# A change to a kernel

A Trainium2 kernel in raw Bass. Each change is traced through the code before it is run; then its result is given, and at the end why.

## The inputs

From the reference program:

~~~python
kernel_name = 'mk_metaformer_d1_conv_nhwc1024_r4_0f139f'
~~~

The reference program's inputs, by name, type and shape:

~~~text
x: float32 [8, 16, 16, 256]
L0_conv_Wq: float32 [256, 256]
L0_conv_bq: float32 [256]
L0_conv_Wk: float32 [256, 256]
L0_conv_bk: float32 [256]
L0_conv_Wv: float32 [256, 256]
L0_conv_bv: float32 [256]
L0_conv_Wo: float32 [256, 256]
L0_conv_bo: float32 [256]
L0_conv_sigma: float32 [1]
L0_ffn_wg: float32 [256, 8]
L0_ffn_w1: float32 [8, 256, 1024]
L0_ffn_w2: float32 [8, 1024, 256]
~~~

## The kernel

This version passes the check below. Parts that the changes do not touch are left out, as marked.

~~~python
import numpy as np
from contextlib import ExitStack
import concourse.bass as bass
from concourse import mybir
B, HH, WW, D = 8, 16, 16, 256
TB = HH * WW
N = B * TB
P = 128
DC = D // P
NT = N // P
E, F = 8, 1024
CAP = N // E
FC = F // P
EPS_C, EPS_T = 1e-6, 1e-5
COL_TOK, COL_GATE, COL_NMR, COL_RSTD = D, D + 1, D + 2, D + 3
RW = D + 4
NOWHERE = 2 * N
OFF = -1e30
# ... lines 19 to 43 stand in the diff
def wait(eng, sem, value):
    if isinstance(value, int) and value <= 0:
        return
    eng.wait_ge(sem, value)
class Chain:
    def __init__(self, eng, sem, start, steps):
        self.eng, self.sem, self.start, self.steps, self.n = eng, sem, start, steps, 0
    def mark(self, instruction):
        instruction.then_inc(self.sem, 1)
        self.n += 1
    def done(self, instruction=None):
        if instruction is not None:
            self.mark(instruction)
# ... lines 57 to 64 stand in the diff
        def sb(name, shape, dt=f32):
            return ctx.enter_context(nc.sbuf_tensor(name, shape, dt))
        def bank(name):
# ... lines 68 to 84 stand in the diff
        wg_sb = sb("wg_sb", [P, DC, E])
        sigma_sb = sb("sigma_sb", [P, 1])
        decay = sb("decay", [P, 2])
        mask_row, mask_col = sb("mask_row", [P, P]), sb("mask_col", [P, 2 * TB])
        a_sb = sb("a_sb", [P, DC, D])
        woT = sb("woT", [P, DC, D])
        mT = sb("mT", [P, DC, D])
# ... lines 92 to 98 stand in the diff
        xn = sb("xn", [P, 2, D])
        xb = [sb(f"xb{j}", [P, 2, D]) for j in range(2)]
        xT = [sb(f"xT{j}", [P, DC, TB]) for j in range(2)]
        qT = [sb(f"qT{j}", [P, DC, TB]) for j in range(2)]
        v_sb = sb("v_sb", [P, 2, D])
# ... lines 104 to 109 left out
        row = [sb(f"row{j}", [P, 2, RW]) for j in range(2)]
# ... lines 111 to 114 left out
        lmax, shifted, lexp = sb("lmax", [P, 2]), sb("shifted", [P, 2, E]), sb("lexp", [P, 2, E])
        ranked, rmax = sb("ranked", [P, 2, E]), sb("rmax", [P, 2])
        chosen = sb("chosen", [P, 2, E], bf16)
        both = sb("both", [P, E], bf16)
        before = [sb(f"before{j}", [P, E], bf16) for j in range(2)]
        gsum = sb("gsum", [P, 2])
# ... lines 121 to 132 stand in the diff
        def halves(j):
            return banks[j][:, :].rearrange("p (a b) -> p a b", a=2)
# ... lines 135 to 147 stand in the diff
        y_sent = [sem(f"y_sent{j}") for j in range(2)]
        slots_empty, empty_ready = sem("slots_empty"), sem("empty_ready")
        tables = sem("tables")
        setup_step = sem("setup_step")
        fold_a, fold_wo, fold_m, fold_b = sem("fold_a"), sem("fold_wo"), sem("fold_m"), sem("fold_b")
        a_ready, wo_ready, m_ready, b_ready = sem("a_ready"), sem("wo_ready"), sem("m_ready"), sem("b_ready")
        var_ready, rstd_ready, nmr_ready = sem("var_ready"), sem("rstd_ready"), sem("nmr_ready")
        xn_ready, xb_ready = sem("xn_ready"), sem("xb_ready")
        xT_made, xT_ready = sem("xT_made"), sem("xT_ready")
# ... lines 157 to 161 left out
        o_made, x2_ready = sem("o_made"), sem("x2_ready")
        var2_ready, rstd2_ready, xn2_ready = sem("var2_ready"), sem("rstd2_ready"), sem("xn2_ready")
        x2T_made, x2T_ready = sem("x2T_made"), sem("x2T_ready")
        logit_made, shifted_ready, lexp_ready = sem("logit_made"), sem("shifted_ready"), sem("lexp_ready")
# ... lines 166 to 174 stand in the diff
        block = ctx.enter_context(nc.Block())
        x_view = x.rearrange("b h w d -> (b h w) d").rearrange("(t p) d -> p t d", p=P)
        out_rows = out.rearrange("b h w d -> (b h w) d")
        out_view = out_rows.rearrange("(t p) d -> p t d", p=P)
        slots_view = slots.rearrange("(t p) r -> p t r", p=P)
        w1_view = w1.rearrange("e (c p) f -> e p c f", p=P)
        w2_view = w2.rearrange("e (c p) d -> e p c d", p=P)
        def matrix(w):
            return w.rearrange("(c p) d -> p c d", p=P)
        def pairs(eng, first, last, body):
            assert (last - first) % 2 == 1
            with eng.Fori(0, (last - first + 1) // 2) as turn:
                for step in range(2):
                    n = first + step
                    body(turn + n // 2, n % 2)
        def peeled(n, body, **how):
# ... lines 191 to 224 stand in the diff
            pool.wait_ge(token_ready, 1)
            nc.gpsimd.memset(empty[:, COL_TOK:COL_TOK + 1].bitcast(i32), NOWHERE).then_inc(empty_ready, 1)
            for g, (a, b) in enumerate(((0, 4), (4, NT))):
# ... lines 228 to 234 stand in the diff
                    nc.gpsimd.indirect_dma_start(
                        slots, bass.IndirectOffsetOnAxis(ap=slot[j][:, t:t + 1].bitcast(u32), axis=0),
# ... lines 237 to 253 stand in the diff
            for j in range(2):
                pool.wait_ge(x2_stored[j], 16 * (B // 2))
            def scatter_y(k, j):
                wait_apart(pool, y_ready[j], k + 1, pool_passed)
                for c in range(2):
# ... lines 259 to 265 stand in the diff
            for d in range(DC):
# ... lines 267 to 279 stand in the diff
            step.then_inc(fold_b, 1)
            def transpose_x(k, j):
                i = 2 * k + j
                pe.wait_ge(xn_ready, i + 1)
                wait(pe, xT_ready, i)
# ... lines 285 to 287 left out
                step.then_inc(xT_made, 1)
            def query(k, j):
                i = 2 * k + j
                pe.wait_ge(xT_ready, i + 1)
                wait(pe, q_ready, 2 * i)
# ... lines 293 to 296 left out
            def batch(k, j, before_it=True, next_one=True):
# ... lines 298 to 300 left out
                wait(pe, top_ready, i)
# ... lines 302 to 305 left out
                wait(pe, v_ready, i)
# ... lines 307 to 317 left out
                wait(pe, pT_ready, i)
# ... lines 319 to 322 left out
                if before_it:
                    logits(i - 1)
                pe.wait_ge(pT_ready, i + 1)
                pe.wait_ge(v_ready, i + 1)
                wait(pe, x2_ready, i)
# ... lines 328 to 346 stand in the diff
                step.then_inc(logit_made, 1)
            def counts(i, j):
                pe.wait_ge(chosen_ready, i + 1)
                nc.tensor.matmul(ps_count[:, 0, :], upper[:, :], chosen[:, 0, :], start=True, stop=False)
                nc.tensor.matmul(ps_count[:, 0, :], ones[:, :], before[j][:, :], start=False, stop=True)
                nc.tensor.matmul(ps_count[:, 1, :], upper[:, :], chosen[:, 1, :], start=True, stop=False)
                nc.tensor.matmul(ps_count[:, 1, :], ones[:, :], chosen[:, 0, :], start=False, stop=False)
                nc.tensor.matmul(ps_count[:, 1, :], ones[:, :], before[j][:, :], start=False, stop=True).then_inc(count_made, 1)
            peeled(0, transpose_x)
            pe.wait_ge(wo_ready, 1)
            for d in range(DC):
                for m in range(DC):
                    step = nc.tensor.matmul(ps_v[:, d, :], wv_sb[:, m, d * P:(d + 1) * P], woT[:, m, :], start=m == 0, stop=m == DC - 1)
            step.then_inc(fold_m, 1)
            for m in range(DC):
                step = nc.tensor.matmul(banks[5][:, 0:D], bv_wide[:, m, :], woT[:, m, :], start=m == 0, stop=m == DC - 1)
            step.then_inc(fold_b, 1)
            pe.wait_ge(a_ready, 1)
            peeled(0, query)
            pe.wait_ge(m_ready, 1)
            pe.wait_ge(b_ready, 1)
            peeled(0, batch, before_it=False)
            pairs(pe, 1, B - 2, batch)
            peeled(B - 1, batch, next_one=False)
            transpose_x2(B - 1)
            logits(B - 1)
            counts(B - 1, (B - 1) % 2)
# ... lines 374 to 403 stand in the diff
                if two_on:
                    gather_T(k + 1, j)
                expert_out(k, j)
            peeled(0, gather_T)
            peeled(1, gather_T)
# ... lines 409 to 427 stand in the diff
            nc.scalar.activation(woT[:, :, :], ps_s, ACT.Copy).then_inc(wo_ready, 1)
# ... lines 429 to 434 stand in the diff
                for d in range(DC):
# ... lines 436 to 441 stand in the diff
                    nc.scalar.activation(e_row[:, t, :], s_row[:, t, :], ACT.Exp, bias=ntop[:, 2 + t:3 + t], accum_out=esum[:, 2 + t:3 + t]).then_inc(e_ready, 1)
                if before_it:
                    transposed_x2(i - 1)
                act.wait_ge(v_made, i + 1)
                wait(act, o_made, i)
                nc.scalar.activation(v_sb[:, :, :], ps_v, ACT.Copy).then_inc(v_ready, 1)
# ... lines 448 to 450 left out
                nc.scalar.activation(pT[:, :, :], ps_pT, ACT.Copy).then_inc(pT_ready, 1)
                if before_it:
# ... lines 453 to 483 stand in the diff
            pairs(act, 0, E - 3, expert)
            peeled(E - 2, expert, two_on=False)
        @block.vector
        def _(dve):
            setup = Chain(dve, setup_step, 0, None)
# ... lines 489 to 492 left out
            def first_norm(a, b):
                for i in range(a, b):
                    if i % 4 == 0:
                        dve.wait_ge(x_in[i // 4], 16)
                    setup.mark(nc.vector.bn_stats(stats[:, i, :], x_sb[:, i, :]))
                setup.done()
                for i in range(a, b):
                    setup.mark(nc.vector.bn_aggr(mean_var[:, i, :], stats[:, i, :]))
                setup.done()
                nc.vector.tensor_scalar(var_eps[:, a:b], mean_var[:, a:b, 1], EPS_C, None, ALU.add).then_inc(var_ready, 1)
            def first_norm_offsets(g, a, b):
# ... lines 504 to 538 stand in the diff
            first_norm(4, NT)
            first_norm_offsets(1, 4, NT)
            dve.wait_ge(nmr_ready, 2)
            def maxima(k, j):
                i = 2 * k + j
                chain = Chain(dve, attn_step, 8 * i, 5)
# ... lines 545 to 553 left out
                nc.vector.tensor_scalar(ntop[:, :], top[:, :], -1.0, None, ALU.mult).then_inc(top_ready, 1)
            def probabilities(k, j):
                i = 2 * k + j
                chain = Chain(dve, attn_step, 8 * i + 4, 3)
                dve.wait_ge(e_ready, 4 * i + 4)
                chain.done(nc.vector.reciprocal(einv[:, :], esum[:, :]))
                wait(dve, pT_made, i)
# ... lines 561 to 563 left out
                own = [prob[:, t, t * P:(t + 1) * P] for t in range(2)]
                nc.vector.scalar_tensor_tensor(own[0], e_row[:, 0, :], einv[:, 2:3], own[0], ALU.mult, ALU.add).then_inc(attn_step, 1)
                nc.vector.scalar_tensor_tensor(own[1], e_row[:, 1, :], einv[:, 3:4], own[1], ALU.mult, ALU.add).then_inc(prob_ready, 1)
            def residual(k, j):
                i = 2 * k + j
# ... lines 569 to 576 stand in the diff
                    chain.mark(nc.vector.bn_stats(stats2[:, t, :], row[j][:, t, 0:D]))
                chain.done()
                dve.sem_inc(dve_passed, 1)
                for t in range(2):
                    chain.mark(nc.vector.bn_aggr(mean_var2[:, t, :], stats2[:, t, :]))
                chain.done()
                nc.vector.tensor_scalar(var_eps2[:, :], mean_var2[:, :, 1], EPS_T, None, ALU.add).then_inc(var2_ready, 1)
            def normalised(k, j):
                i = 2 * k + j
# ... lines 586 to 592 stand in the diff
                step.then_inc(xn2_ready, 1)
            def wide(a):
# ... lines 595 to 613 stand in the diff
                chain = Chain(dve, place_step, 6 * i, 6)
                dve.wait_ge(lexp_ready, i + 1)
                chain.mark(nc.vector.tensor_reduce(gsum[:, :], lexp[:, :, :], axis=AX.X, op=ALU.add))
                dve.wait_ge(count_made, i + 1)
# ... lines 618 to 621 left out
                chain.done(nc.vector.scalar_tensor_tensor(place[:, :], rmax[:, :], -float(CAP), loc[:, :], ALU.mult, ALU.add))
                nc.vector.scalar_tensor_tensor(slot[j][:, :], place[:, :], float(CAP * E - 1), over[:, :], ALU.add, ALU.add).then_inc(slot_ready, 1)
                chain.close()
            def batch(k, j, before_it=True, next_one=True):
# ... lines 626 to 633 stand in the diff
                if next_one:
                    transposed_x(*((k, 1) if j == 0 else (k + 1, 0)))
                probabilities(k, j)
# ... lines 637 to 651 stand in the diff
                                                   sl[:, bass.ds(r, 1), COL_NMR:COL_NMR + 1], ALU.mult, ALU.add)
# ... lines 653 to 659 stand in the diff
                    r = 4 * k + 2 * j + t
# ... lines 661 to 675 stand in the diff
    import concourse.bacc as bacc
# ... lines 677 to 684 stand in the diff
    slots = nc.dram_tensor("slots", [N, RW], mybir.dt.float32, kind="Internal").ap()
    out = nc.dram_tensor("out_0", [B, HH, WW, D], mybir.dt.float32, kind="ExternalOutput").ap()
    build(nc, *args, slots, out)
    r = run_bass_kernel_spmd(nc, [arrays], core_ids=[0])
    return r.results[0]["out_0"]
~~~

## The check

Each version is built for the chip and then run in the instruction-level simulator with its race detector on. The run must end, and the outputs must be finite and agree with the reference within bounds. A version can fail by a data race, a semaphore race, a deadlock, NaN or inf, wrong values, a read of memory that it has not written, or a refusal by the build. The simulator fills memory that was never written with NaN and refuses most reads of bytes that still belong to an earlier tile.

## Change 1, to the kernel above

~~~diff
--- before.py
+++ after.py
@@ -19,25 +19,18 @@
 def shape_constants():
     p = np.arange(P)
     k = np.arange(P)
+    kk = np.arange(TB)
     same_row = (p[:, None] // WW) == (k[None, :] // WW)
-    dist_row = np.where(same_row, (p[:, None] % WW - k[None, :] % WW) ** 2, 0).astype(np.float32)
-    off_row = np.where(same_row, 0.0, OFF).astype(np.float32)
-    kk = np.arange(TB)
-    dist_col, off_col = [], []
-    for t in range(TB // P):
-        q = t * P + p
-        same_col = (q[:, None] % WW) == (kk[None, :] % WW)
-        dist_col.append(np.where(same_col, (q[:, None] // WW - kk[None, :] // WW) ** 2, 0))
-        off_col.append(np.where(same_col, 0.0, OFF))
-    dist_col = np.concatenate(dist_col, 1).astype(np.float32)
-    off_col = np.concatenate(off_col, 1).astype(np.float32)
+    dist_row = np.where(same_row, (p[:, None] % WW - k[None, :] % WW) ** 2, 0)
+    same_col = (p[:, None] % WW) == (kk[None, :] % WW)
+    dist_col = [np.where(same_col, ((t * P + p[:, None]) // WW - kk[None, :] // WW) ** 2, 0) for t in range(TB // P)]
+    upper = k[:, None] <= k[None, :]
+    rank = np.tile(E - np.arange(E), (P, 2))
+    table = np.concatenate([upper, dist_row, ~same_row, *dist_col, ~same_col, rank], 1).astype(np.float16)
     ident = np.eye(P, dtype=np.float32)
-    upper = (k[:, None] <= k[None, :]).astype(np.float32)
-    rank = np.tile(E - np.arange(E), (P, 2)).astype(np.float32)
-    f = np.concatenate([ident, upper, dist_row, off_row, dist_col, off_col, rank], 1)
     token = (np.arange(NT)[None, :] * P + p[:, None]).astype(np.int32)
-    return np.ascontiguousarray(f), np.ascontiguousarray(token)
-CONST_W = 4 * P + 4 * TB + 2 * E
+    return np.ascontiguousarray(table), ident, np.ascontiguousarray(token)
+TABLE_W = 3 * P + 3 * TB + 2 * E
 def wait_apart(eng, sem, value, passed):
     wait(eng, sem, value)
     eng.sem_inc(passed, 1)
@@ -57,8 +50,8 @@
         self.eng.wait_ge(self.sem, self.start + self.n)
     def close(self):
         assert self.n == self.steps, (self.n, self.steps)
-def build(nc, x, Wq, bq, Wk, bk, Wv, bv, Wo, bo, sigma, wg, w1, w2, consts, tokens, slots, out):
-    f32, bf16, i32, u32 = mybir.dt.float32, mybir.dt.bfloat16, mybir.dt.int32, mybir.dt.uint32
+def build(nc, x, Wq, bq, Wk, bk, Wv, bv, Wo, bo, sigma, wg, w1, w2, tables_in, eye, tokens, slots, out):
+    f32, f32r, f16, bf16, i32, u32 = mybir.dt.float32, mybir.dt.float32r, mybir.dt.float16, mybir.dt.bfloat16, mybir.dt.int32, mybir.dt.uint32
     ALU, ACT, AX = mybir.AluOpType, mybir.ActivationFunctionType, mybir.AxisListType
     ctx = ExitStack()
     with ctx:
@@ -68,17 +61,17 @@
             return ctx.enter_context(nc.psum_tensor(name, [P, 512], f32))
         def sem(name):
             return ctx.enter_context(nc.semaphore(name))
-        const = sb("const", [P, CONST_W])
-        ident = const[:, 0:P]
-        upper_f = const[:, P:2 * P]
-        dist_row, off_row = const[:, 2 * P:3 * P], const[:, 3 * P:4 * P]
-        c0 = 4 * P
-        dist_col, off_col = const[:, c0:c0 + 2 * TB], const[:, c0 + 2 * TB:c0 + 4 * TB]
-        rank = const[:, c0 + 4 * TB:c0 + 4 * TB + 2 * E]
+        table = sb("table", [P, TABLE_W], f16)
+        upper_in, dist_row, far_row = (table[:, n * P:(n + 1) * P] for n in range(3))
+        dist_col, far_col = table[:, 3 * P:3 * P + 2 * TB], table[:, 3 * P + 2 * TB:3 * P + 3 * TB]
+        rank = table[:, 3 * P + 3 * TB:TABLE_W].rearrange("p (a b) -> p a b", a=2)
+        ident_sb = sb("ident", [P, P])
+        ident = ident_sb[:, :]
         token = sb("token", [P, NT], i32)
         upper = sb("upper", [P, P], bf16)
         ones = sb("ones", [P, P], bf16)
-        wq_sb, wk_sb, wv_sb, wo_sb = (sb(n, [P, DC, D]) for n in ("wq_sb", "wk_sb", "wv_sb", "wo_sb"))
+        w1_in_sb, w2_in_sb = sb("w1_in_sb", [P, DC, F]), sb("w2_in_sb", [P, FC, D])
+        wq_sb, wk_sb, wv_sb, wo_sb = (w2_in_sb[:, DC * n:DC * (n + 1), :] for n in range(4))
         bq_sb, bv_sb = sb("bq_sb", [P, DC]), sb("bv_sb", [P, DC])
         bv_wide = sb("bv_wide", [P, DC, P])
         bo_sb = sb("bo_sb", [P, D])
@@ -92,7 +85,9 @@
         qbias = sb("qbias", [P, DC])
         obias = sb("obias", [P, D])
         minus_half = sb("minus_half", [P, NT])
-        x_sb = sb("x_sb", [P, NT, D])
+        sl_sb = sb("sl", [P, NT * RW])
+        sl = sl_sb[:, :].rearrange("p (t r) -> p t r", t=NT)
+        x_sb = sl_sb[:, 0:NT * D].rearrange("p (t d) -> p t d", t=NT)
         stats = sb("stats", [P, NT, 6])
         mean_var = sb("mean_var", [P, NT, 2])
         var_eps, rstd, nmr = sb("var_eps", [P, NT]), sb("rstd", [P, NT]), sb("nmr", [P, NT])
@@ -121,12 +116,11 @@
         counted, loc, over, place = sb("counted", [P, 2, E]), sb("loc", [P, 2]), sb("over", [P, 2]), sb("place", [P, 2])
         slot = [sb(f"slot{j}", [P, 2], i32) for j in range(2)]
         empty = sb("empty", [P, RW])
-        sl = sb("sl", [P, NT, RW])
         xs = [sb(f"xs{j}", [P, 2, D]) for j in range(2)]
-        xgT = [sb(f"xgT{j}", [P, DC, CAP]) for j in range(2)]
-        w1_sb = [sb(f"w1_sb{j}", [P, DC, F]) for j in range(2)]
-        w2_sb = [sb(f"w2_sb{j}", [P, FC, D]) for j in range(2)]
-        hT = [sb(f"hT{j}", [P, FC, CAP]) for j in range(2)]
+        xg_high, xg_low = ([sb(f"xg_{n}{j}", [P, DC, CAP], f32r) for j in range(2)] for n in ("high", "low"))
+        w1_high, w1_low = ([sb(f"w1_{n}{j}", [P, DC, F], f32r) for j in range(2)] for n in ("high", "low"))
+        w2_high, w2_low = ([sb(f"w2_{n}{j}", [P, FC, D], f32r) for j in range(2)] for n in ("high", "low"))
+        h_high, h_low = ([sb(f"h_{n}{j}", [P, FC, CAP], f32r) for j in range(2)] for n in ("high", "low"))
         y = [sb(f"y{j}", [P, 2, D]) for j in range(2)]
         goal = [sb(f"goal{j}", [P, 2], i32) for j in range(2)]
         banks = [bank(f"bank{j}") for j in range(8)]
@@ -135,13 +129,14 @@
         ps_xT, ps_q, ps_s, ps_v, ps_pT, ps_o, ps_x2T = (halves(j) for j in range(7))
         ps_logit = banks[7][:, 0:2 * E].rearrange("p (a b) -> p a b", a=2)
         ps_count = banks[7][:, 2 * E:4 * E].rearrange("p (a b) -> p a b", a=2)
-        ps_h = [halves(0), halves(1)]
+        ps_h = [halves(n) for n in range(FC // 2)]
         ps_gT = halves(6)
         ps_y = [halves(4), halves(5)]
-        const_in, weights_in, small_in = sem("const_in"), sem("weights_in"), sem("small_in")
+        const_in, eye_in, weights_in, small_in = sem("const_in"), sem("eye_in"), sem("weights_in"), sem("small_in")
         x_in = [sem(f"x_in{j}") for j in range(4)]
-        w1_in = [sem(f"w1_in{j}") for j in range(2)]
-        w2_in = [sem(f"w2_in{j}") for j in range(2)]
+        w1_in, w2_in = sem("w1_in"), sem("w2_in")
+        w1_high_ready, w1_split, w2_high_ready, w2_split = (sem(n) for n in ("w1_high_ready", "w1_split", "w2_high_ready", "w2_split"))
+        row_free, y_free = sem("row_free"), sem("y_free")
         slots_in = [sem(f"slots_in{j}") for j in range(2)]
         x2_stored = [sem(f"x2_stored{j}") for j in range(2)]
         row_sent = [sem(f"row_sent{j}") for j in range(2)]
@@ -166,9 +161,9 @@
         chosen_ready, count_made, slot_ready = sem("chosen_ready"), sem("count_made"), sem("slot_ready")
         token_ready = sem("token_ready")
         attn_step, norm_step = sem("attn_step"), sem("norm_step")
-        choose_step, place_step = sem("choose_step"), sem("place_step")
+        choose_step, place_step, total_step = sem("choose_step"), sem("place_step"), sem("total_step")
         xs_ready, gT_made, gT_ready = sem("xs_ready"), sem("gT_made"), sem("gT_ready")
-        h_made, h_ready = sem("h_made"), sem("h_ready")
+        xg_split, h_made, h_high_ready, h_split = sem("xg_split"), sem("h_made"), sem("h_high_ready"), sem("h_split")
         y_made, y_ready = sem("y_made"), [sem(f"y_ready{j}") for j in range(2)]
         goal_ready = sem("goal_ready")
         pool_passed, dve_passed = sem("pool_passed"), sem("dve_passed")
@@ -191,34 +186,55 @@
             body(n // 2, n % 2, **how)
         @block.sync
         def _(sp):
-            for g in range(4):
+            sp.dma_start(x_sb[:, 0:4, :], x_view[:, 0:4, :]).then_inc(x_in[0], 16)
+            sp.dma_start(wk_sb, matrix(Wk)).then_inc(weights_in, 16)
+            sp.dma_start(wv_sb, matrix(Wv)).then_inc(weights_in, 16)
+            for g in range(1, 4):
                 sp.dma_start(x_sb[:, 4 * g:4 * g + 4, :], x_view[:, 4 * g:4 * g + 4, :]).then_inc(x_in[g], 16)
+            sp.sem_inc(row_free, 4)
+            sp.wait_ge(xT_made, 1)
             sp.wait_ge(empty_ready, 1)
             sp.dma_start(slots_view, empty[:, None, :].to_broadcast([P, NT, RW])).then_inc(slots_empty, 16)
-            for e in range(2):
-                sp.dma_start(w1_sb[e][:, :, :], w1_view[e]).then_inc(w1_in[e], 16)
-                sp.dma_start(w2_sb[e][:, :, :], w2_view[e]).then_inc(w2_in[e], 16)
+            sp.dma_start(w1_in_sb[:, :, :], w1_view[0]).then_inc(w1_in, 16)
+            sp.wait_ge(fold_m, 1)
+            sp.dma_start(w2_in_sb[:, :, :], w2_view[0]).then_inc(w2_in, 16)
             def store_x2(k, j):
                 sp.wait_ge(x2_ready, 2 * k + j + 1)
                 sp.dma_start(out_view[:, bass.ds(4 * k + 2 * j, 2), :], row[j][:, :, 0:D]).then_inc(x2_stored[j], 16)
-            pairs(sp, 0, B - 1, store_x2)
-            for j in range(2):
-                sp.wait_ge(row_sent[j], 32 * (B // 2))
+                sp.wait_ge(x2_stored[j], 16 * (k + 1))
+                sp.sem_inc(row_free, 1)
+                sp.wait_ge(row_sent[j], 32 * (k + 1))
+                sp.sem_inc(row_free, 1)
+            peeled(0, store_x2)
+            sp.wait_ge(w1_split, 1)
+            sp.dma_start(w1_in_sb[:, :, :], w1_view[1]).then_inc(w1_in, 16)
+            sp.wait_ge(w2_split, 1)
+            sp.dma_start(w2_in_sb[:, :, :], w2_view[1]).then_inc(w2_in, 16)
+            pairs(sp, 1, B - 2, store_x2)
+            peeled(B - 1, store_x2)
             def load_slots(k, j):
                 wait(sp, slots_in[j], 16 * k)
                 sp.dma_start(sl[:, bass.ds(4 * k + 2 * j, 2), :], slots_view[:, bass.ds(4 * k + 2 * j, 2), :]).then_inc(slots_in[j], 16)
             peeled(0, load_slots)
             peeled(1, load_slots)
+            sp.wait_ge(w1_split, 2)
+            sp.dma_start(w1_in_sb[:, :, :], w1_view[2]).then_inc(w1_in, 16)
             pairs(sp, 2, E - 1, load_slots)
-            def load_weights(k, j):
-                sp.wait_ge(h_made, (FC // 2) * (2 * k + j - 1))
-                sp.dma_start(w1_sb[j][:, :, :], w1_view[2 * k + j]).then_inc(w1_in[j], 16)
-                sp.wait_ge(y_made, 2 * k + j - 1)
-                sp.dma_start(w2_sb[j][:, :, :], w2_view[2 * k + j]).then_inc(w2_in[j], 16)
-            pairs(sp, 2, E - 1, load_weights)
+            sp.sem_inc(y_free, 2)
+            def load_weights(k, j, w1_too=True):
+                e = 2 * k + j
+                sp.wait_ge(w2_split, e)
+                sp.dma_start(w2_in_sb[:, :, :], w2_view[e]).then_inc(w2_in, 16)
+                if w1_too:
+                    sp.wait_ge(w1_split, e + 1)
+                    sp.dma_start(w1_in_sb[:, :, :], w1_view[e + 1]).then_inc(w1_in, 16)
+                sp.wait_ge(y_sent[j], 32 * k)
+                sp.sem_inc(y_free, 1)
+            pairs(sp, 2, E - 3, load_weights)
+            peeled(E - 2, load_weights)
+            peeled(E - 1, load_weights, w1_too=False)
             for j in range(2):
                 sp.wait_ge(y_sent[j], 32 * (E // 2))
-                sp.wait_ge(x2_stored[j], 16 * (B // 2))
         @block.gpsimd
         def _(pool):
             nc.gpsimd.memset(empty[:, :], 0.0).then_inc(token_ready, 1)
@@ -228,7 +244,6 @@
                 pool.wait_ge(var_ready, g + 1)
                 nc.gpsimd.tensor_tensor(rstd[:, a:b], var_eps[:, a:b], minus_half[:, a:b], ALU.pow).then_inc(rstd_ready, 1)
             pool.wait_ge(b_ready, 1)
-            pool.wait_ge(slots_empty, 16)
             def scatter_rows(k, j):
                 wait_apart(pool, slot_ready, 2 * k + j + 1, pool_passed)
                 for t in range(2):
@@ -237,17 +252,21 @@
                         row[j][:, t, :], None, bounds_check=N - 1, oob_is_err=False).then_inc(row_sent[j], 16)
             def batch(k, j, before_it=True):
                 i = 2 * k + j
-                wait(pool, x2_ready, i - 1)
                 nc.gpsimd.tensor_tensor(xb[j][:, :, :], x_sb[:, bass.ds(4 * k + 2 * j, 2), :],
                                         obias[:, None, :].to_broadcast([P, 2, D]), ALU.add).then_inc(xb_ready, 1)
-                if before_it:
-                    if j == 1:
-                        scatter_rows(k, 0)
-                    else:
-                        scatter_rows(k - 1, 1)
                 pool.wait_ge(var2_ready, i + 1)
                 nc.gpsimd.tensor_tensor(row[j][:, :, COL_RSTD], var_eps2[:, :], minus_half[:, 0:2], ALU.pow).then_inc(rstd2_ready, 1)
+                if before_it:
+                    scatter_rows(*((k, 0) if j == 1 else (k - 1, 1)))
+            def split_w2(n, j):
+                pool.wait_ge(w2_high_ready, n + 1)
+                for part in range(2):
+                    half = slice(part * FC // 2, (part + 1) * FC // 2)
+                    step = nc.gpsimd.tensor_tensor(w2_low[j][:, half, :], w2_in_sb[:, half, :], w2_high[j][:, half, :].bitcast(f32), ALU.subtract)
+                step.then_inc(w2_split, 1)
             peeled(0, batch, before_it=False)
+            split_w2(0, 0)
+            pool.wait_ge(slots_empty, 16)
             pairs(pool, 1, B - 2, batch)
             peeled(B - 1, batch)
             scatter_rows(B // 2 - 1, 1)
@@ -259,7 +278,12 @@
                     nc.gpsimd.indirect_dma_start(
                         out_rows, bass.IndirectOffsetOnAxis(ap=goal[j][:, c:c + 1].bitcast(u32), axis=0),
                         y[j][:, c, :], None, bounds_check=N - 1, oob_is_err=False).then_inc(y_sent[j], 16)
-            pairs(pool, 0, E - 1, scatter_y)
+            def expert(k, j):
+                split_w2(2 * k + j + 1, 1 - j)
+                scatter_y(k, j)
+            pairs(pool, 0, E - 3, expert)
+            peeled(E - 2, expert)
+            peeled(E - 1, scatter_y)
         @block.tensor
         def _(pe):
             pe.wait_ge(weights_in, 64)
@@ -267,13 +291,12 @@
                 for c in range(DC):
                     step = nc.tensor.matmul(ps_q[:, d, :], wq_sb[:, c, d * P:(d + 1) * P], wk_sb[:, c, :], start=c == 0, stop=c == DC - 1)
             step.then_inc(fold_a, 1)
-            pe.wait_ge(const_in, 32)
+            pe.wait_ge(eye_in, 16)
             for c in range(DC):
                 for m in range(DC):
                     step = nc.tensor.transpose(ps_s[:, m, c * P:(c + 1) * P], wo_sb[:, c, m * P:(m + 1) * P], ident)
             step.then_inc(fold_wo, 1)
             pe.wait_ge(small_in, 80)
-            pe.wait_ge(tables, 1)
             for d in range(DC):
                 for c in range(DC):
                     step = nc.tensor.matmul(banks[7][:, 4 * E + d:4 * E + d + 1], wk_sb[:, c, d * P:(d + 1) * P], bq_sb[:, c:c + 1], start=c == 0, stop=c == DC - 1)
@@ -328,19 +351,17 @@
                 for t in range(2):
                     for c in range(2):
                         step = nc.tensor.matmul(ps_o[:, t, :], pT[:, c, t * P:(t + 1) * P], v_sb[:, c, :], start=c == 0, stop=c == 1)
+                    if t == 0 and before_it:
+                        counts(i - 1, 1 - j)
                 step.then_inc(o_made, 1)
-                if before_it:
-                    counts(i - 1, 1 - j)
             def transpose_x2(i):
                 pe.wait_ge(xn2_ready, i + 1)
-                wait(pe, x2T_ready, i)
                 for t in range(2):
                     for c in range(DC):
                         step = nc.tensor.transpose(ps_x2T[:, c, t * P:(t + 1) * P], xn2[:, t, c * P:(c + 1) * P], ident)
                 step.then_inc(x2T_made, 1)
             def logits(i):
                 pe.wait_ge(x2T_ready, i + 1)
-                wait(pe, slot_ready, i)
                 for t in range(2):
                     for c in range(DC):
                         step = nc.tensor.matmul(ps_logit[:, t, :], x2T[:, c, t * P:(t + 1) * P], wg_sb[:, c, :], start=c == 0, stop=c == DC - 1)
@@ -374,30 +395,37 @@
             def gather_T(k, j):
                 e = 2 * k + j
                 pe.wait_ge(xs_ready, e + 1)
-                wait(pe, gT_ready, e)
+                wait(pe, xg_split, e)
                 for t in range(2):
                     for c in range(DC):
                         step = nc.tensor.transpose(ps_gT[:, c, t * P:(t + 1) * P], xs[j][:, t, c * P:(c + 1) * P], ident)
                 step.then_inc(gT_made, 1)
+            def three_passes(out_ap, stationary, moving, start, stop):
+                (a_high, a_low), (b_high, b_low) = stationary, moving
+                nc.tensor.matmul(out_ap, a_high, b_high, start=start, stop=False)
+                nc.tensor.matmul(out_ap, a_high, b_low, start=False, stop=False)
+                return nc.tensor.matmul(out_ap, a_low, b_high, start=False, stop=stop)
             def hidden(k, j):
                 e = 2 * k + j
-                pe.wait_ge(w1_in[j], 16 * (k + 1))
-                pe.wait_ge(gT_ready, e + 1)
+                pe.wait_ge(w1_split, e + 1)
+                pe.wait_ge(xg_split, e + 1)
                 for q in range(FC // 2):
-                    wait(pe, h_ready, (FC // 2) * e + q - 1)
+                    wait(pe, h_split, (FC // 2) * (e - 1) + q + 1)
                     for u in range(2):
-                        f = 2 * q + u
+                        f = slice((2 * q + u) * P, (2 * q + u + 1) * P)
                         for c in range(DC):
-                            step = nc.tensor.matmul(ps_h[q % 2][:, u, :], w1_sb[j][:, c, f * P:(f + 1) * P], xgT[j][:, c, :], start=c == 0, stop=c == DC - 1)
+                            step = three_passes(ps_h[q][:, u, :], (w1_high[j][:, c, f], w1_low[j][:, c, f]),
+                                                (xg_high[j][:, c, :], xg_low[j][:, c, :]), c == 0, c == DC - 1)
                     step.then_inc(h_made, 1)
             def expert_out(k, j):
                 e = 2 * k + j
-                pe.wait_ge(w2_in[j], 16 * (k + 1))
-                pe.wait_ge(h_ready, (FC // 2) * (e + 1))
-                wait(pe, y_ready[j], k)
-                for t in range(2):
+                pe.wait_ge(w2_split, e + 1)
+                pe.wait_ge(h_split, (FC // 2) * (e + 1))
+                for t in range(2):
+                    own = slice(t * P, (t + 1) * P)
                     for f in range(FC):
-                        step = nc.tensor.matmul(ps_y[j][:, t, :], hT[j][:, f, t * P:(t + 1) * P], w2_sb[j][:, f, :], start=f == 0, stop=f == FC - 1)
+                        step = three_passes(ps_y[j][:, t, :], (h_high[j][:, f, own], h_low[j][:, f, own]),
+                                            (w2_high[j][:, f, :], w2_low[j][:, f, :]), f == 0, f == FC - 1)
                 step.then_inc(y_made, 1)
             def expert(k, j, two_on=True):
                 hidden(*((k, 1) if j == 0 else (k + 1, 0)))
@@ -409,19 +437,31 @@
             peeled(0, hidden)
             pairs(pe, 0, E - 3, expert)
             peeled(E - 2, expert, two_on=False)
+            pe.wait_ge(y_ready[1], E // 2 - 1)
             peeled(E - 1, expert_out)
         @block.scalar
         def _(act):
-            for dst, src in ((wq_sb, Wq), (wk_sb, Wk), (wo_sb, Wo), (wv_sb, Wv)):
-                act.dma_start(dst[:, :, :], matrix(src)).then_inc(weights_in, 16)
-            act.dma_start(const[:, :], consts).then_inc(const_in, 16)
-            act.dma_start(token[:, :], tokens).then_inc(const_in, 16)
+            act.dma_start(wq_sb, matrix(Wq)).then_inc(weights_in, 16)
+            act.dma_start(ident_sb[:, :], eye).then_inc(eye_in, 16)
+            act.dma_start(wo_sb, matrix(Wo)).then_inc(weights_in, 16)
             with nc.allow_non_contiguous_dma(reason="bias columns of 128"):
                 act.dma_start(bq_sb[:, :], bq.rearrange("(c p) -> p c", p=P)).then_inc(small_in, 16)
                 act.dma_start(bv_sb[:, :], bv.rearrange("(c p) -> p c", p=P)).then_inc(small_in, 16)
             act.dma_start(sigma_sb[:, :], sigma[None, :].to_broadcast([P, 1])).then_inc(small_in, 16)
             act.dma_start(bo_sb[:, :], bo[None, :].to_broadcast([P, D])).then_inc(small_in, 16)
             act.dma_start(wg_sb[:, :, :], wg.rearrange("(c p) e -> p c e", p=P)).then_inc(small_in, 16)
+            act.dma_start(table[:, :], tables_in).then_inc(const_in, 16)
+            act.dma_start(token[:, :], tokens).then_inc(const_in, 16)
+            def normalised_x(k, j):
+                i = 2 * k + j
+                wait(act, xT_made, i)
+                for t in range(2):
+                    r = 4 * k + 2 * j + t
+                    step = nc.scalar.activation(xn[:, t, :], x_sb[:, bass.ds(r, 1), :], ACT.Identity,
+                                                scale=rstd[:, bass.ds(r, 1)], bias=nmr[:, bass.ds(r, 1)])
+                step.then_inc(xn_ready, 1)
+            act.wait_ge(nmr_ready, 1)
+            peeled(0, normalised_x)
             act.wait_ge(fold_a, 1)
             nc.scalar.activation(a_sb[:, :, :], ps_q, ACT.Copy).then_inc(a_ready, 1)
             act.wait_ge(fold_wo, 1)
@@ -429,6 +469,7 @@
             act.wait_ge(fold_m, 1)
             nc.scalar.activation(mT[:, :, :], ps_v, ACT.Copy).then_inc(m_ready, 1)
             act.wait_ge(b_ready, 1)
+            act.wait_ge(nmr_ready, 2)
             def query(k, j):
                 i = 2 * k + j
                 act.wait_ge(q_made, i + 1)
@@ -436,6 +477,8 @@
                     nc.scalar.activation(qT[j][:, d, :], ps_q[:, d, :], ACT.Identity, bias=qbias[:, d:d + 1]).then_inc(q_ready, 1)
             def batch(k, j, before_it=True, next_one=True):
                 i = 2 * k + j
+                if next_one:
+                    normalised_x(*((k, 1) if j == 0 else (k + 1, 0)))
                 act.wait_ge(top_ready, i + 1)
                 for t in range(2):
                     nc.scalar.activation(e_col[:, t, :], s_col[:, t, :], ACT.Exp, bias=ntop[:, t:t + 1], accum_out=esum[:, t:t + 1]).then_inc(e_ready, 1)
@@ -453,31 +496,46 @@
                     gate_exp(i - 1)
             def transposed_x2(i):
                 act.wait_ge(x2T_made, i + 1)
-                wait(act, logit_made, i)
                 nc.scalar.activation(x2T[:, :, :], ps_x2T, ACT.Copy).then_inc(x2T_ready, 1)
             def gate_exp(i):
                 act.wait_ge(shifted_ready, i + 1)
                 nc.scalar.activation(lexp[:, :, :], shifted[:, :, :], ACT.Exp).then_inc(lexp_ready, 1)
+            def split_w(high, loaded, raw, ready, n, j):
+                act.wait_ge(loaded, 16 * (n + 1))
+                parts = raw.shape[1] // 2
+                for part in range(2):
+                    half = slice(part * parts, (part + 1) * parts)
+                    step = nc.scalar.activation(high[j][:, half, :], raw[:, half, :], ACT.Copy)
+                step.then_inc(ready, 1)
+            def split_w1(n, j):
+                split_w(w1_high, w1_in, w1_in_sb, w1_high_ready, n, j)
+            def split_w2(n, j):
+                split_w(w2_high, w2_in, w2_in_sb, w2_high_ready, n, j)
             peeled(0, query)
             peeled(0, batch, before_it=False)
+            split_w1(0, 0)
+            split_w2(0, 0)
             pairs(act, 1, B - 2, batch)
             peeled(B - 1, batch, next_one=False)
             transposed_x2(B - 1)
             gate_exp(B - 1)
             def gathered_T(k, j):
                 act.wait_ge(gT_made, 2 * k + j + 1)
-                wait(act, h_made, (FC // 2) * (2 * k + j - 1))
-                nc.scalar.activation(xgT[j][:, :, :], ps_gT, ACT.Copy).then_inc(gT_ready, 1)
-            def hidden(k, j):
-                e = 2 * k + j
-                wait(act, y_made, e - 1)
+                nc.scalar.activation(xg_high[j][:, :, :], ps_gT, ACT.Copy).then_inc(gT_ready, 1)
+            def hidden(k, j, w2_next=None):
+                e = 2 * k + j
                 for q in range(FC // 2):
                     act.wait_ge(h_made, (FC // 2) * e + q + 1)
-                    nc.scalar.activation(hT[j][:, 2 * q:2 * q + 2, :], ps_h[q % 2], ACT.Relu).then_inc(h_ready, 1)
+                    nc.scalar.activation(h_high[j][:, 2 * q:2 * q + 2, :], ps_h[q], ACT.Relu).then_inc(h_high_ready, 1)
+                    if q == 1 and w2_next:
+                        split_w2(*w2_next)
             def expert(k, j, two_on=True):
-                hidden(*((k, 1) if j == 0 else (k + 1, 0)))
+                e = 2 * k + j
+                hidden(*((k, 1) if j == 0 else (k + 1, 0)), w2_next=(e + 1, 1 - j))
                 if two_on:
                     gathered_T(k + 1, j)
+                    split_w1(e + 2, j)
+            split_w1(1, 1)
             peeled(0, gathered_T)
             peeled(1, gathered_T)
             peeled(0, hidden)
@@ -504,35 +562,28 @@
                 dve.wait_ge(rstd_ready, g + 1)
                 nc.vector.scalar_tensor_tensor(nmr[:, a:b], mean_var[:, a:b, 0], -1.0, rstd[:, a:b], ALU.mult, ALU.mult).then_inc(nmr_ready, 1)
             first_norm(0, 4)
+            first_norm_offsets(0, 0, 4)
             dve.wait_ge(small_in, 80)
             for c in range(DC):
                 setup.mark(nc.vector.tensor_scalar(bv_wide[:, c, :], bv_wide[:, c, :], bv_sb[:, c:c + 1], None, ALU.mult))
             dve.wait_ge(const_in, 32)
-            nc.vector.tensor_copy(upper[:, :], upper_f).then_inc(tables, 1)
+            setup.mark(nc.vector.tensor_scalar(mask_row[:, :], far_row, OFF, None, ALU.mult))
+            for t in range(2):
+                setup.mark(nc.vector.tensor_scalar(mask_col[:, t * TB:(t + 1) * TB], far_col, OFF, None, ALU.mult))
+            setup.mark(nc.vector.tensor_copy(upper[:, :], upper_in))
             setup.done(nc.vector.tensor_tensor(decay[:, 0:1], sigma_sb[:, :], sigma_sb[:, :], ALU.mult))
             setup.done(nc.vector.reciprocal(decay[:, 1:2], decay[:, 0:1]))
             setup.done(nc.vector.tensor_scalar(decay[:, 0:1], decay[:, 1:2], -0.5, None, ALU.mult))
-            setup.mark(nc.vector.scalar_tensor_tensor(mask_row[:, :], dist_row, decay[:, 0:1], off_row, ALU.mult, ALU.add))
-            setup.mark(nc.vector.scalar_tensor_tensor(mask_col[:, :], dist_col, decay[:, 0:1], off_col, ALU.mult, ALU.add))
-            first_norm_offsets(0, 0, 4)
+            setup.mark(nc.vector.scalar_tensor_tensor(mask_row[:, :], dist_row, decay[:, 0:1], mask_row[:, :], ALU.mult, ALU.add))
+            setup.mark(nc.vector.scalar_tensor_tensor(mask_col[:, :], dist_col, decay[:, 0:1], mask_col[:, :], ALU.mult, ALU.add))
             dve.wait_ge(fold_b, 1)
-            setup.mark(nc.vector.tensor_copy(qbias[:, :], banks[7][:, 4 * E:4 * E + DC]))
-            def normalised_x(k, j):
-                i = 2 * k + j
-                wait(dve, xT_made, i)
-                for t in range(2):
-                    r = 4 * k + 2 * j + t
-                    step = nc.vector.tensor_scalar(xn[:, t, :], x_sb[:, bass.ds(r, 1), :], rstd[:, bass.ds(r, 1)],
-                                                   nmr[:, bass.ds(r, 1)], ALU.mult, ALU.add)
-                step.then_inc(xn_ready, 1)
+            nc.vector.tensor_copy(qbias[:, :], banks[7][:, 4 * E:4 * E + DC]).then_inc(tables, 1)
             def transposed_x(k, j):
                 i = 2 * k + j
                 dve.wait_ge(xT_made, i + 1)
                 wait(dve, v_made, i - 1)
                 wait(dve, s_made, i - 1)
                 nc.vector.tensor_copy(xT[j][:, :, :], ps_xT).then_inc(xT_ready, 1)
-            dve.wait_ge(nmr_ready, 1)
-            peeled(0, normalised_x)
             peeled(0, transposed_x)
             dve.wait_ge(fold_b, 2)
             nc.vector.scalar_tensor_tensor(obias[:, :], banks[5][:, 0:D], 2.0, bo_sb[:, :], ALU.mult, ALU.add).then_inc(b_ready, 1)
@@ -569,8 +620,7 @@
                 chain = Chain(dve, norm_step, 5 * i, 4)
                 dve.wait_ge(o_made, i + 1)
                 dve.wait_ge(xb_ready, i + 1)
-                wait(dve, x2_stored[j], 16 * k)
-                wait(dve, row_sent[j], 32 * k)
+                dve.wait_ge(row_free, 2 * i + 2)
                 nc.vector.tensor_tensor(row[j][:, :, 0:D], ps_o, xb[j][:, :, :], ALU.add).then_inc(x2_ready, 1)
                 dve.wait_ge(x2_ready, i + 1)
                 for t in range(2):
@@ -586,7 +636,6 @@
                 chain = Chain(dve, norm_step, 5 * i + 4, 1)
                 dve.wait_ge(rstd2_ready, i + 1)
                 chain.done(nc.vector.scalar_tensor_tensor(row[j][:, :, COL_NMR], mean_var2[:, :, 0], -1.0, row[j][:, :, COL_RSTD], ALU.mult, ALU.mult))
-                wait(dve, x2T_made, i)
                 for t in range(2):
                     step = nc.vector.tensor_scalar(xn2[:, t, :], row[j][:, t, 0:D], row[j][:, t, COL_RSTD:COL_RSTD + 1],
                                                    row[j][:, t, COL_NMR:COL_NMR + 1], ALU.mult, ALU.add)
@@ -595,19 +644,21 @@
                 return a.unsqueeze(2).to_broadcast([P, 2, E])
             def choose(k, j):
                 i = 2 * k + j
-                chain = Chain(dve, choose_step, 6 * i, 6)
+                chain = Chain(dve, choose_step, 4 * i, 4)
                 dve.wait_ge(logit_made, i + 1)
                 chain.done(nc.vector.tensor_reduce(lmax[:, :], ps_logit, axis=AX.X, op=ALU.max))
                 nc.vector.tensor_tensor(shifted[:, :, :], ps_logit, wide(lmax[:, :]), ALU.subtract).then_inc(shifted_ready, 1)
                 dve.wait_ge(shifted_ready, i + 1)
-                chain.done(nc.vector.scalar_tensor_tensor(ranked[:, :, :], shifted[:, :, :], 0.0, rank.rearrange("p (a b) -> p a b", a=2), ALU.is_equal, ALU.mult))
+                chain.done(nc.vector.scalar_tensor_tensor(ranked[:, :, :], shifted[:, :, :], 0.0, rank, ALU.is_equal, ALU.mult))
                 chain.done(nc.vector.tensor_reduce(rmax[:, :], ranked[:, :, :], axis=AX.X, op=ALU.max))
-                nc.vector.tensor_tensor(chosen[:, :, :], rank.rearrange("p (a b) -> p a b", a=2), wide(rmax[:, :]), ALU.is_equal).then_inc(chosen_ready, 1)
-                wait(dve, count_made, i)
-                dve.wait_ge(chosen_ready, i + 1)
+                nc.vector.tensor_tensor(chosen[:, :, :], rank, wide(rmax[:, :]), ALU.is_equal).then_inc(chosen_ready, 1)
+                chain.mark(nc.vector.tensor_copy(row[j][:, :, COL_TOK].bitcast(i32), token[:, bass.ds(4 * k + 2 * j, 2)]))
+                chain.close()
+            def running_totals(k, j):
+                i = 2 * k + j
+                chain = Chain(dve, total_step, 2 * i, 2)
                 chain.done(nc.vector.tensor_tensor(both[:, :], chosen[:, 0, :], chosen[:, 1, :], ALU.add))
-                chain.done(nc.vector.tensor_tensor(before[1 - j][:, :], before[j][:, :], both[:, :], ALU.add))
-                chain.mark(nc.vector.tensor_copy(row[j][:, :, COL_TOK].bitcast(i32), token[:, bass.ds(4 * k + 2 * j, 2)]))
+                chain.mark(nc.vector.tensor_tensor(before[1 - j][:, :], before[j][:, :], both[:, :], ALU.add))
                 chain.close()
             def place_rows(k, j):
                 i = 2 * k + j
@@ -626,8 +677,6 @@
                 kb, jb = (k, 0) if j == 1 else (k - 1, 1)
                 if before_it:
                     residual(kb, jb)
-                if next_one:
-                    normalised_x(*((k, 1) if j == 0 else (k + 1, 0)))
                 maxima(k, j)
                 if before_it:
                     normalised(kb, jb)
@@ -637,15 +686,10 @@
                 if before_it:
                     choose(kb, jb)
                     place_rows(kb, jb)
-            peeled(0, batch, before_it=False)
-            pairs(dve, 1, B - 2, batch)
-            peeled(B - 1, batch, next_one=False)
-            for part in (residual, normalised, choose, place_rows):
-                peeled(B - 1, part)
+                    running_totals(kb, jb)
             def gathered(k, j):
                 e = 2 * k + j
                 dve.wait_ge(slots_in[j], 16 * (k + 1))
-                wait(dve, gT_made, e - 1)
                 for t in range(2):
                     r = 4 * k + 2 * j + t
                     step = nc.vector.tensor_scalar(xs[j][:, t, :], sl[:, bass.ds(r, 1), 0:D], sl[:, bass.ds(r, 1), COL_RSTD:COL_RSTD + 1],
@@ -653,7 +697,7 @@
                 step.then_inc(xs_ready, 1)
             def output_rows(k, j):
                 e = 2 * k + j
-                wait(dve, y_sent[j], 32 * k)
+                dve.wait_ge(y_free, e + 1)
                 nc.vector.tensor_copy(goal[j][:, :], sl[:, bass.ds(4 * k + 2 * j, 2), COL_TOK].bitcast(i32)).then_inc(goal_ready, 1)
                 dve.wait_ge(y_made, e + 1)
                 for t in range(2):
@@ -661,15 +705,43 @@
                     step = nc.vector.scalar_tensor_tensor(y[j][:, t, :], ps_y[j][:, t, :], sl[:, bass.ds(r, 1), COL_GATE:COL_GATE + 1],
                                                           sl[:, bass.ds(r, 1), 0:D], ALU.mult, ALU.add)
                 step.then_inc(y_ready[j], 1)
+            def split_w1(n, j):
+                dve.wait_ge(w1_high_ready, n + 1)
+                for c in range(DC):
+                    step = nc.vector.tensor_tensor(w1_low[j][:, c, :], w1_in_sb[:, c, :], w1_high[j][:, c, :].bitcast(f32), ALU.subtract)
+                step.then_inc(w1_split, 1)
+            def gathered_low(k, j):
+                dve.wait_ge(gT_ready, 2 * k + j + 1)
+                nc.vector.tensor_tensor(xg_low[j][:, :, :], ps_gT, xg_high[j][:, :, :].bitcast(f32), ALU.subtract).then_inc(xg_split, 1)
+            def hidden_low(k, j):
+                e = 2 * k + j
+                for q in range(FC // 2):
+                    dve.wait_ge(h_high_ready, (FC // 2) * e + q + 1)
+                    nc.vector.scalar_tensor_tensor(h_low[j][:, 2 * q:2 * q + 2, :], ps_h[q], 0.0,
+                                                   h_high[j][:, 2 * q:2 * q + 2, :].bitcast(f32), ALU.max, ALU.subtract).then_inc(h_split, 1)
             def expert(k, j, two_on=True):
                 if two_on:
                     gathered(k + 1, j)
+                hidden_low(*((k, 1) if j == 0 else (k + 1, 0)))
+                if two_on:
+                    gathered_low(k + 1, j)
+                    split_w1(2 * k + j + 2, j)
                 output_rows(k, j)
-            peeled(0, gathered)
-            peeled(1, gathered)
+            peeled(0, batch, before_it=False)
+            split_w1(0, 0)
+            pairs(dve, 1, B - 2, batch)
+            peeled(B - 1, batch, next_one=False)
+            for part in (residual, normalised, choose, place_rows):
+                peeled(B - 1, part)
+            split_w1(1, 1)
+            for n in range(2):
+                peeled(n, gathered)
+            for n in range(2):
+                peeled(n, gathered_low)
+            peeled(0, hidden_low)
             pairs(dve, 0, E - 3, expert)
             peeled(E - 2, expert, two_on=False)
-            peeled(E - 1, expert, two_on=False)
+            peeled(E - 1, output_rows)
 _INS = ["x", "L0_conv_Wq", "L0_conv_bq", "L0_conv_Wk", "L0_conv_bk", "L0_conv_Wv", "L0_conv_bv", "L0_conv_Wo",
         "L0_conv_bo", "L0_conv_sigma", "L0_ffn_wg", "L0_ffn_w1", "L0_ffn_w2"]
 def kernel(**inputs):
@@ -677,8 +749,8 @@
     from concourse.bass_utils import run_bass_kernel_spmd
     nc = bacc.Bacc("TRN2", target_bir_lowering=False, num_devices=1)
     arrays, args = {}, []
-    table, token = shape_constants()
-    for name, a in [(n, inputs[n]) for n in _INS] + [("consts", table), ("tokens", token)]:
+    table, ident, token = shape_constants()
+    for name, a in [(n, inputs[n]) for n in _INS] + [("tables", table), ("eye", ident), ("tokens", token)]:
         a = np.ascontiguousarray(a)
         arrays[f"in_{name}"] = a
         args.append(nc.dram_tensor(f"in_{name}", a.shape, mybir.dt.from_np(a.dtype), kind="ExternalInput").ap())
~~~

### Trace

1. The hunks, in order:
- Constants become an fp16 `table`, a separate `ident` and `token`; `TABLE_W` replaces `CONST_W`.
- `build` takes `tables_in, eye`. `wq_sb` to `wo_sb` become views of `w2_in_sb`, and `x_sb` a view of `sl_sb`.
- The f32r pairs `xg_*`, `w1_*`, `w2_*`, `h_*` are added.
- `ps_h` now covers banks 0 to 3.
- sync: loads reordered, one staging buffer per weight, forwarded frees.
- gpsimd: `split_w2` added, `scatter_rows` moved.
- tensor: `eye_in` replaces `const_in`; `pe.wait_ge(tables, 1)` is removed; `counts` moves inside the output loop; several waits go; three-pass matmuls arrive.
- scalar: DMAs reordered, `normalised_x` arrives, splits added.
- vector: `first_norm_offsets(0, 0, 4)` moves up, masks are made in two steps, `tables` moves to the `qbias` copy, `running_totals` is separated, low parts added.
- host: three constant arrays are passed.

2. Table layout. `upper`, `dist_row` and `~same_row` take 3P = 384 columns, two `dist_col` blocks 512, `~same_col` 256 and `rank` 16. That is 1168 = `TABLE_W`, and the slices match. One `~same_col` serves both t because 128 is a multiple of `WW`. The largest value, 225, is exact in fp16. `far_row` times `OFF` goes into an fp32 tile. The in-place additions follow three `setup.done` calls, which wait for the mask writes. Closed.

3. Does `w2_in_sb` get overwritten while the projections still use it? The load follows `sp.wait_ge(fold_m, 1)`. The Wq, Wk and Wo reads precede the `wv_sb` matmuls on the tensor queue, and the Trainium skill says matmuls start and complete in program order. `bv_wide` and `woT`, read after `fold_m`, are separate tiles. Closed.

4. Do `sl` loads overwrite `x_sb` too early? `load_slots` follows `store_x2(B - 1)`, which waits `row_sent[j]` at 32·4 = 128. The other parity is met in the preceding store. The last `scatter_rows` waits `slot_ready` 8, which vector raises after `residual(B - 1)` has waited `xb_ready` 8, and the last `normalised_x` precedes the attention chain feeding that row. Closed.

5. `row_free`: it starts at 4, and each store adds 2. `residual(i)` needs 2i + 2: 2 and 4 for i = 0, 1; 6 for i = 2, after store 0; 16 for i = 7, after stores 0 to 5. The scatter of row i − 2 sits in gpsimd `batch(i-1)`, needing only `var2_ready` i and `slot_ready` i − 1. Both come before vector reaches `residual(i)`. No cycle.

6. The removed `pe.wait_ge(tables, 1)`. In the old vector stream, `tables` rose on the `upper` copy, behind the two writes
`setup.mark(nc.vector.tensor_scalar(bv_wide[:, c, :], bv_wide[:, c, :], bv_sb[:, c:c + 1], None, ALU.mult))`.
So the old wait stood between those writes and the tensor engine's reads of `bv_wide`, as well as of `upper`. Does another wait now do this? The read is
`step = nc.tensor.matmul(banks[5][:, 0:D], bv_wide[:, m, :], woT[:, m, :], ...)`.

7. The tensor engine's waits before that read, in order:
- `weights_in` 64, `eye_in` 16 and `small_in` 80 are all DMA completions. `small_in` says `bv_sb` landed, not that it was multiplied into `bv_wide`.
- `transpose_x` for i = 0 waits `xn_ready` 1; `wait(pe, xT_ready, 0)` emits nothing. Lines 285 to 287, left out, have room for the two loops and the transpose; no wait is printed there.
- `pe.wait_ge(wo_ready, 1)` comes from scalar.

8. What do `xn_ready` 1 and `wo_ready` 1 imply about vector? Scalar's `normalised_x` follows `act.wait_ge(nmr_ready, 1)`. `nmr_ready` 1 now rises in `first_norm_offsets(0, 0, 4)`, placed directly after `first_norm(0, 4)` and before `dve.wait_ge(small_in, 80)` and the `bv_wide` loop. In the old order, those offsets came after the masks, so even `xn_ready` stood behind `bv_wide`. The two moves together remove both paths. `wo_ready` adds only `fold_a` and `fold_wo`, both raised by the tensor engine.

9. Could the new `tables` increment help? It is on the `qbias` copy behind `dve.wait_ge(fold_b, 1)`, and no printed line waits on `tables` any longer. `a_ready`, `m_ready` and `b_ready` are waited for only after the `bv_wide` matmul. `fold_b` runs from tensor to vector and says nothing the other way. So vector's two writes and the tensor read of the same bytes have no ordering. On a fast tensor queue the read takes the unmultiplied contents; on a slow one it is right by timing alone. This is a write-read race in SBUF.

10. Other reads formerly behind `tables`: `upper` is read in `counts` after `chosen_ready`, which comes much later in vector's stream. `qbias` is read by scalar after `b_ready` 1, later than the copy in vector order. Only `bv_wide` is exposed.

11. `choose` marks 4 steps against `4 * i, 4`. `running_totals` marks 2; its first `done` waits 2i + 1, covering the previous `before` write. It reads `chosen` after `place_rows` has seen `count_made`, which needed `chosen_ready`. `counts` writes bank 7 while `ps_o` is bank 5. The next `logits(i)` waits on `x2T_ready`, which descends from `normalised(i)`, after `place_rows(i-1)`. The dropped waits here are covered.

12. Expert phase. `hidden(e)` at q waits `h_split` 4(e − 1) + q + 1, so the previous expert's vector read of bank q has ended, and scalar's before it. In `expert_out(e)`, `h_split` 4(e + 1) comes from `hidden_low(e)`, which follows `output_rows(e-2)`. For e = 7 there is also `y_ready[1]` at 3. Each bank's two groups run one after the other, so a second start does not disturb an open group.

13. Staging: w1[2] waits `w1_split` 2, made before the expert loop. w2[2] waits `w2_split` 2, made in gpsimd `expert(0)` from data loaded early. Expert 2's output needs `y_free` 3, met after `y_sent[0]` 32. No wait cycle appears. gpsimd's subtraction touches SBUF only, and PSUM subtractions are on vector with one PSUM input.

14. Weighing: the only fault found is the unordered `bv_wide` access in setup. It exists in the dependency graph on every schedule and precedes any expert work. Wrong values from a stale `bv_wide` would be a consequence of the same race. The forecast is that the race detector reports the tensor engine's read of `bv_wide` against vector's multiplication.

Verdict before the run: it fails with a data race (chance of passing: 6 in 100).

### Result

The version failed with a data race.

~~~text
RaceCondition: Single-core race (core 0)
READ(bv_wide) without proper synchronization with prior op WRITE(bv_wide) which is DVE instruction #15, but this READ is only synchronized with DVE instructions through #14.
Prior Instruction I-1440 : DVE TensorScalarPtr wait:S[small_in]>=80 out=[dt.float32@bv_wide_set:[[256, 128], [1, 128]]] in=[dt.float32@bv_wide_set:[[256, 128], [1, 128]], dt.float32@bv_sb_set:[[2, 128], [1, 1]]] op0=AluOpType.mult reverse0=False op1=AluOpType.bypass reverse1=False apply_transpose=False is_tensor_scalar_addr=False is_scalar_tensor_tensor=False is_tensor_tensor_scan=False negate_second_output=False  update:S[setup_step]++1
Current Instruction I-411 :  PE Matmult out=[dt.float32@bank5_set:[[512, 128], [1, 256]]] in=[dt.float32@woT_set:[[512, 128], [1, 256]], dt.float32@bv_wide_set:[[256, 128], [1, 128]]] start_tensor_calc=True stop_tensor_calc=False tile_size=(128, 128) tile_position=(0, 0) 
~~~

## Trying a fix

Steps 6 to 9 found this fault: I-411 on PE reads `bv_wide` in the `banks[5]` matmul, ordered behind DVE only through #14, while I-1440, the multiplication, is #15. A repair needs a tensor wait on vector after both multiplications; `tables` already rises there, on the `qbias` copy.

~~~diff
--- before.py
+++ after.py
@@ -380,4 +380,5 @@
                     step = nc.tensor.matmul(ps_v[:, d, :], wv_sb[:, m, d * P:(d + 1) * P], woT[:, m, :], start=m == 0, stop=m == DC - 1)
             step.then_inc(fold_m, 1)
+            pe.wait_ge(tables, 1)
             for m in range(DC):
                 step = nc.tensor.matmul(banks[5][:, 0:D], bv_wide[:, m, :], woT[:, m, :], start=m == 0, stop=m == DC - 1)
~~~

Before the `qbias` copy raises `tables`, the `setup.done` calls have waited for both `bv_wide` writes, so the new wait orders them before the matmul. The copy needs `fold_b` 1, which the tensor engine raises earlier in its stream, so no wait cycle forms. The old position, ahead of that increment, would deadlock. The remaining risk is a second fault hidden behind the first, in the split weights or the thinned waits; none shows in the printed lines. Chance of passing: 85 in 100.

The patched version passed the check.

The run confirms that `pe.wait_ge(tables, 1)` orders the read behind both multiplications, and no second fault appeared; the patched version was not run on a chip. The patch cures the fault but adds more order than needed: the `banks[5]` matmul now also waits for `const_in`, the masks and the `qbias` copy; `peeled(0, query)` already stood behind them through `xT_ready` 1, which vector raises after that copy. An increment on the second `bv_wide` multiplication, waited for there, would also serve.

## Why change 1 failed

The rule is the Trainium skill's: engines run in parallel, and only semaphores order them. The passing kernel had two protections: the wait for `tables`, raised behind both multiplications, and `normalised_x`, which ran on vector after them. The change took away both. A chip can therefore read an unmultiplied `bv_wide` and get a wrong `obias` (not run).

The trace in hindsight. The deciding steps are 7 to 9, and the run bears them out. Step 5 is incomplete: "needing only `var2_ready` i and `slot_ready` i − 1" fails at i = 2, where `batch(1)` also stands behind `split_w2(0, 0)` and `pool.wait_ge(slots_empty, 16)`; no cycle follows. Step 7 rested on left-out lines inside `transpose_x`; the message agrees with it. The patched version's pass settles for the simulator the doubts of steps 3 to 5 and 10 to 13, whose lines the patch leaves alone apart from its added wait.

To carry over. When a change removes a wait, or moves its increment along the producer's queue, list every buffer written or read before the old increment and find, for each conflicting access on another engine behind the old wait, a wait that still implies the earlier access; a DMA semaphore for the input does not cover the compute on it.
